# A change to a kernel

A Trainium2 kernel in raw Bass. Each change is traced through the code before it is run; then its result is given, and at the end why.

## The inputs

From the reference program:

~~~python
kernel_name = 'mk_seq_postln_d2_jaxref_r4_d9ccb4'
~~~

The reference program's inputs, by name, type and shape:

~~~text
L0_attn_x: float32 [4, 512, 512]
L0_attn_W_qkv: float32 [512, 3072]
L0_attn_W_out: float32 [2048, 512]
L0_attn_s: float32 [1, 8, 4]
L0_ffn_lut: float32 [16]
L0_ffn_gate_idx: int32 [1376, 512]
L0_ffn_up_idx: int32 [1376, 512]
L0_ffn_down_idx: int32 [512, 1376]
L1_attn_W_Q: float32 [32, 512, 64]
L1_attn_W_K: float32 [8, 512, 64]
L1_attn_W_V: float32 [8, 512, 64]
L1_attn_W_O: float32 [8, 64, 512]
L1_ffn_w_gate_up: float32 [4096, 512]
L1_ffn_w_proj: float32 [512, 2048]
~~~

## The kernel

This version passes the check below. Parts that the changes do not touch are left out, as marked.

~~~python
from contextlib import ExitStack
import concourse.bass as bass
from concourse import mybir
ALU = mybir.AluOpType
ACT = mybir.ActivationFunctionType
AX = mybir.AxisListType
F32 = mybir.dt.float32
F32R = mybir.dt.float32r
BF16 = mybir.dt.bfloat16
U16 = mybir.dt.uint16
I32 = mybir.dt.int32
P = 128
B, L, D = 4, 512, 512
KT = D // P
QT = L // P
# ... lines 16 to 24 left out
INTER = 1376
IT = (INTER + P - 1) // P
LUT = 16
LUT_COLS = 2 * KT * INTER + IT * D
LUT_CHUNKS = 64
LC = LUT_COLS // LUT_CHUNKS
HID = 4 * D
HT = HID // P
Q_COLS = KT * 2 * HID + HT * D
# ... lines 34 to 38 left out
class Shared:
    def __init__(self, nc):
        self.nc = nc
        self.used = []
# ... lines 43 to 45 left out
def stand(s, engine):
    engine.sem_inc(s.stood, 1)
def clear_semaphores(s):
    with s.nc.Block() as block:
        @block.sync
        def _(sp):
            for sem in s.used:
                sp.sem_clear(sem)
# ... lines 54 to 63 left out
def load_and_transpose(s, xT_hi, xT_lo):
    nc = s.nc
    with ExitStack() as ctx:
# ... lines 67 to 72 left out
        block = ctx.enter_context(nc.Block())
        @block.sync
        def _(sp):
            sp.dma_start(s.ident[:], s.ident_d).then_inc(ident_in, 16)
            for b in range(B):
                sp.dma_start(s.x[:, QT * b:QT * (b + 1), :],
                             s.x_d[b].rearrange("(t p) d -> p t d", p=P)).then_inc(x_in[b], 16)
        @block.tensor
        def _(pe):
            pe.wait_ge(ident_in, 16)
            for b in range(B):
                pe.wait_ge(x_in[b], 16)
                for kt in range(KT):
                    n = b * KT + kt
                    if n >= 2:
                        pe.wait_ge(lo_done, n - 1)
                    for t in range(QT):
                        last = nc.tensor.transpose(s.T[:, n % 2, P * t:P * (t + 1)],
                                                   s.x[:, QT * b + t, P * kt:P * (kt + 1)], s.ident[:])
                    last.then_inc(t_ready, 1)
        @block.scalar
        def _(act):
            for n in range(B * KT):
                act.wait_ge(t_ready, n + 1)
                nc.scalar.copy(xT_hi[:, n % KT, L * (n // KT):L * (n // KT + 1)],
                               s.T[:, n % 2, :]).then_inc(hi_done, 1)
        @block.vector
        def _(dve):
            for n in range(B * KT):
                cols = slice(L * (n // KT), L * (n // KT + 1))
                dve.wait_ge(hi_done, n + 1)
                nc.vector.tensor_tensor(xT_lo[:, n % KT, cols], s.T[:, n % 2, :],
                                        xT_hi[:, n % KT, cols].bitcast(F32), ALU.subtract).then_inc(lo_done, 1)
# ... lines 106 to 116 left out
TURNS = {}
# ... lines 118 to 140 left out
def first_attention(s, xT_hi, xT_lo):
    nc = s.nc
    with ExitStack() as ctx:
# ... lines 144 to 220 left out
        block = ctx.enter_context(nc.Block())
        o_bank = (s.O[:], s.S[:, 3, :])
# ... lines 223 to 238 left out
        def _(sp):
            sp.dma_start(cos[:], s.cos_d).then_inc(const_in, 16)
            sp.dma_start(sin[:], s.sin_d).then_inc(const_in, 16)
            sp.dma_start(sink[:], s.sink_d).then_inc(const_in, 16)
            sp.dma_start(lut[:], s.lut_d).then_inc(const_in, 16)
            sp.dma_start(rope_x[:, 0:2 * P], s.window_d).then_inc(const_in, 16)
            sp.dma_start(FULL_RAW, s.wqkv_d[0]).then_inc(raw_in, 16)
            def store(g, c):
                sp.wait_ge(sel_done, SEL + SEL * (CPG * g + c + 1))
                sp.dma_start(s.w32_d[CPG * g + c], wsel[:, c % 2, :]).then_inc(w_stored[c % 2], 16)
            def group(g, before):
                for n in range(CPG):
                    if n == 0:
                        sp.wait_ge(raw_lo, 2 * g + 1)
                        sp.dma_start(raw[:, 0:NPAIR * D].rearrange("p (k n) -> p k n", k=NPAIR),
                                     s.wout_d[g]).then_inc(raw_in, 16)
                    if n == CPG // 2:
                        sp.wait_ge(raw_lo, 2 * g + 2)
                        sp.dma_start(FULL_RAW, s.wqkv_d[g + 1]).then_inc(raw_in, 16)
                    if n >= 2 or before:
                        store(g, n - 2)
                    sp.wait_ge(idx_used[n % 2], CPG // 2 * g + n // 2)
                    sp.dma_start(idx[:, n % 2, :], s.idx_d[CPG * g + n]).then_inc(idx_in[n % 2], 16)
            group(0, False)
            with sp.Fori(1, NKV) as g:
                group(g, True)
            store(NKV, -2)
            store(NKV, -1)
            for i in range(2):
                sp.wait_ge(w_stored[i], 16 * (LUT_CHUNKS // 2))
            sp.wait_ge(raw_in, 16 * (2 * NKV + 1))
        @block.tensor
        def _(pe):
# ... lines 272 to 281 left out
            def transpose_v(g, slot):
                pe.wait_ge(rope_in, count_before(g, slot, ROPE_COLS))
                stand(s, pe)
# ... lines 285 to 295 left out
            def scores(g, m):
# ... lines 297 to 304 left out
                bank = s.S[:, score_bank(m), :]
# ... lines 306 to 309 left out
                nc.tensor.matmul(s.S[:, score_bank(m), lo:(t + 1) * P], ident_bf[:],
# ... lines 311 to 365 left out
            with pe.Fori(1, NKV) as g:
# ... lines 367 to 371 left out
        def _(pool):
# ... lines 373 to 382 left out
            def rotate(g, at, c):
# ... lines 384 to 386 left out
                nc.gpsimd.tensor_tensor(rope_x[r, :], rope_x[r, :], rope_s[r, :], ALU.add).then_inc(rope_r, 1)
# ... lines 388 to 399 left out
            def candidate(g, u):
# ... lines 401 to 411 left out
                stand(s, pool)
                nc.gpsimd.tensor_scalar(out, bit0[:, c % 2, :], lut_step[:, j:j + 1], lut[:, 2 * j:2 * j + 1],
                                        ALU.mult, ALU.add).then_inc(cand_ready, 1)
            def slot(g, n, before, this):
                if this:
                    candidate(g, n)
                for lag, step in ((1, times_sin), (1, times_cos), (2, rotate), (3, rope_rest)):
                    at = rotated(n, lag)
                    if at is not None and this and (at >= 0 or before):
                        step(g, at, turn_at(at))
# ... lines 422 to 426 left out
            for at in (KV_SLOT - UNIT, Q0_SLOT - UNIT):
                for step in (times_sin, times_cos, rotate, rope_rest):
                    step(0, at, turn_at(at))
            for n in range(TILES):
                slot(0, n, False, True)
            with pool.Fori(1, NKV) as g:
# ... lines 433 to 437 left out
        def _(act):
# ... lines 439 to 458 left out
            def exponentials(g, m, before):
# ... lines 460 to 463 left out
                nc.scalar.activation(probs[:, head % 2, t, :], s.S[:, score_bank(m), :], ACT.Exp,
# ... lines 465 to 525 left out
            with act.Fori(1, NKV) as g:
# ... lines 527 to 531 left out
        def _(dve):
# ... lines 533 to 541 left out
            def select(g, c, i, into, other, order):
# ... lines 543 to 547 left out
                stand(s, dve)
# ... lines 549 to 576 left out
            def maximum(g, m):
                head, t = divmod(m, QT)
                dve.wait_ge(s_ready, TILES * g + m + 1)
                nc.vector.reduce_max(mx[:, head % 2, t:t + 1], s.S[:, score_bank(m), :], AX.X).then_inc(mx_done, 1)
# ... lines 581 to 583 left out
            def denominators(g, half):
                head, two = half // 2, slice(half % 2 * 2, half % 2 * 2 + 2)
                dve.wait_ge(es_done, 2 * NH * g + half + 1)
                nc.vector.tensor_tensor(den[:, two], rs[:, head % 2, two], es[:, head % 2, two],
                                        ALU.add).then_inc(den_done, 1)
                dve.wait_ge(den_done, 2 * NH * g + half + 1)
                nc.vector.reciprocal(rden[:, head % 2, two], den[:, two]).then_inc(rden_done, 1)
            def rope_swap(g, at):
# ... lines 592 to 594 left out
                stand(s, dve)
# ... lines 596 to 614 left out
            def add_output(g, n):
                _, b, t = TURNS[n]
                dve.wait_ge(m_ready, turns_before(g, n) + 1)
                xt = s.x[:, QT * (b % B) + t, :]
                nc.vector.tensor_tensor(xt, xt, s.M[:], ALU.add).then_inc(m_free, 1)
            def slot(g, n, before, this):
# ... lines 621 to 630 left out
                if this and n == 3:
                    if before:
                        dve.wait_ge(es_done, 2 * NH * g)
                        stand(s, dve)
# ... lines 635 to 638 left out
                if this and n == 0:
                    if before:
                        dve.wait_ge(nm_ready, TILES * g)
                        stand(s, dve)
# ... lines 643 to 647 left out
                if head is not None and (before if head < 0 else this):
                    rows = slice(HD * (head % 2), HD * (head % 2 + 1))
                    dve.wait_ge(o_low, NH * g + head + 1)
                    nc.vector.tensor_tensor(o32[rows, :], o_bank[head % 2][0:HD, :], o32[rows, :],
                                            ALU.add).then_inc(o_add, 1)
# ... lines 653 to 677 left out
            dve.wait_ge(const_in, 16 * 5)
            pairs = lut[:].rearrange("p (j two) -> p j two", two=2)
            nc.vector.tensor_tensor(lut_step[:], pairs[:, :, 1], pairs[:, :, 0], ALU.subtract).then_inc(lut_diff, 1)
            dve.wait_ge(raw_hi, 1)
            nc.vector.tensor_tensor(wq[1][:].rearrange("p k n -> p (k n)"), raw[:],
                                    wq[0][:].rearrange("p k n -> p (k n)").bitcast(F32),
                                    ALU.subtract).then_inc(raw_lo, 1)
            rope_swap(0, KV_SLOT - UNIT)
            v_split(0, VT_SLOT - UNIT, 2)
            keys_rest(0, KV_SLOT - UNIT)
            rope_swap(0, Q0_SLOT - UNIT)
            for n in range(TILES):
                slot(0, n, False, True)
            with dve.Fori(1, NKV) as g:
                for n in range(TILES):
                    slot(g, n, True, True)
# ... lines 694 to 700 stand in the diff
        self.mv = sb("mv", [P, QT, 2])
        self.var = sb("var", [P, QT])
        self.dev = sb("dev", [P, QT])
        self.rstd = sb("rstd", [P, QT])
        self.stats_done = sem("stats_done")
        self.mv_done = sem("mv_done")
        self.var_done = sem("var_done")
        self.dev_done = sem("dev_done")
        self.rstd_done = sem("rstd_done")
        self.xn_done = sem("xn_done")
        self.kept = sem("kept")
        self.t_ready = sem("t_ready")
        self.t_hi = sem("t_hi")
        self.t_lo = sem("t_lo")
def norm_stats(s, n, x_of, b, dve, half=None):
    nc = s.nc
    tiles = range(QT) if half is None else range(QT // 2 * half, QT // 2 * (half + 1))
    for t in tiles:
        nc.vector.bn_stats(n.stats[:, t, :], x_of(t)).then_inc(n.stats_done, 1)
    for t in tiles:
        dve.wait_ge(n.stats_done, QT * b + t + 1)
        stand(s, dve)
        nc.vector.bn_aggr(n.mv[:, t, :], n.stats[:, t, :]).then_inc(n.mv_done, 1)
    if half != 0:
        dve.wait_ge(n.mv_done, QT * b + QT)
        nc.vector.tensor_scalar(n.var[:], n.mv[:, :, 1], EPS, None, ALU.add).then_inc(n.var_done, 1)
def norm_apply(s, n, x_of, xn, b, dve, half=None):
    nc = s.nc
    if half != 1:
        dve.wait_ge(n.dev_done, b + 1)
        nc.vector.reciprocal(n.rstd[:], n.dev[:]).then_inc(n.rstd_done, 1)
        dve.wait_ge(n.rstd_done, b + 1)
    for t in range(QT) if half is None else range(QT // 2 * half, QT // 2 * (half + 1)):
        nc.vector.tensor_scalar(xn[:, t, :], x_of(t), n.mv[:, t, 0:1], n.rstd[:, t:t + 1],
                                ALU.subtract, ALU.mult).then_inc(n.xn_done, 1)
# ... lines 736 to 741 stand in the diff
        stand(s, pool)
        s.nc.gpsimd.tensor_copy(s.x[:, QT * b + t, :], xn[:, t, :]).then_inc(n.kept, 1)
def norm_scalar(s, n, b, act):
    act.wait_ge(n.var_done, b + 1)
    s.nc.scalar.activation(n.dev[:], n.var[:], ACT.Sqrt).then_inc(n.dev_done, 1)
def transpose_tensor(s, n, xn, b, pe, tiles=range(KT)):
    nc = s.nc
    pe.wait_ge(n.xn_done, QT * b + QT)
    for kt in tiles:
        if kt >= 2:
            pe.wait_ge(n.t_lo, KT * b + kt - 1)
        for t in range(QT):
            last = nc.tensor.transpose(s.T[:, kt % 2, P * t:P * (t + 1)], xn[:, t, P * kt:P * (kt + 1)], s.ident[:])
        last.then_inc(n.t_ready, 1)
def transpose_scalar(s, n, xT, b, act):
    for kt in range(KT):
        act.wait_ge(n.t_ready, KT * b + kt + 1)
        s.nc.scalar.copy(xT[0][:, kt, :], s.T[:, kt % 2, :]).then_inc(n.t_hi, 1)
def transpose_vector(s, n, xT, b, dve):
    for kt in range(KT):
        dve.wait_ge(n.t_hi, KT * b + kt + 1)
        s.nc.vector.tensor_tensor(xT[1][:, kt, :], s.T[:, kt % 2, :], xT[0][:, kt, :].bitcast(F32),
                                  ALU.subtract).then_inc(n.t_lo, 1)
def load_split(s, src, whi, wlo, rounds, cols, name):
    nc = s.nc
    with ExitStack() as ctx:
# ... lines 768 to 771 left out
        block = ctx.enter_context(nc.Block())
        @block.sync
        def _(sp):
            for r in range(rounds):
                if r >= 2:
                    sp.wait_ge(lo_done, r - 1)
                dst, of = src(r, raw[:, r % 2, :])
                sp.dma_start(dst, of).then_inc(raw_in[r % 2], 16)
        @block.scalar
        def _(act):
            for r in range(rounds):
                act.wait_ge(raw_in[r % 2], 16 * (r // 2 + 1))
                nc.scalar.copy(whi(r), raw[:, r % 2, :]).then_inc(hi_done, 1)
        @block.vector
        def _(dve):
            for r in range(rounds):
                dve.wait_ge(hi_done, r + 1)
                nc.vector.tensor_tensor(wlo(r), raw[:, r % 2, :], whi(r).bitcast(F32),
                                        ALU.subtract).then_inc(lo_done, 1)
PPB = Q_PIECES // B
def pieces_of(it):
    return range(max(it, 0) * PPB // IT, (it + 1) * PPB // IT)
def first_ffn(s, whi, wlo):
    nc = s.nc
    gate, up, down = 0, KT * INTER, 2 * KT * INTER
    with ExitStack() as ctx:
        sb = lambda name, shape, dt=F32: ctx.enter_context(nc.sbuf_tensor(name, shape, dt))
        sem = lambda name: ctx.enter_context(nc.semaphore(name))
        n = Norm(nc, ctx, "d")
        xn = sb("d_xn", [P, QT, D])
        xT = [sb(f"d_xT_{m}", [P, KT, L], F32R) for m in ("hi", "lo")]
# ... lines 803 to 813 left out
        silu_done = sem("d_silu_done")
# ... lines 815 to 818 left out
        x_added = sem("d_x_added")
        blocks_in = sem("d_blocks_in")
        blocks_cast = sem("d_blocks_cast")
# ... lines 822 to 828 left out
        block = ctx.enter_context(nc.Block())
        def width(it):
            return min(P, INTER - P * it)
        @block.sync
        def _(sp):
            sp.dma_start(q_raw[:, 0, 0:P], s.blocks_d).then_inc(blocks_in, 16)
            sp.wait_ge(blocks_cast, 1)
            with sp.Fori(0, B) as b:
                for q in range(PPB):
                    sp.wait_ge(q_cast, PPB * b + q + 1)
                    sp.dma_start(q_raw[:, q % 2, :], s.wt_d[PPB * b + q]).then_inc(q_in[q % 2], 16)
                    if q >= 1:
                        sp.wait_ge(q_done, PPB * b + q + 2)
                        stand(s, sp)
                        sp.dma_start(s.wq_d[PPB * b + q - 1], q_t[:, (q - 1) % 2, :]).then_inc(q_out[(q - 1) % 2], 16)
                sp.wait_ge(q_done, PPB * b + PPB + 2)
                stand(s, sp)
                sp.dma_start(s.wq_d[PPB * b + PPB - 1], q_t[:, (PPB - 1) % 2, :]).then_inc(q_out[(PPB - 1) % 2], 16)
            for i in range(2):
# ... lines 848 to 856 stand in the diff
                    return mm3(nc, out, [(whi[:, c:c + w], wlo[:, c:c + w]) for c in cols],
                               [(xT[0][:, kt, :], xT[1][:, kt, :]) for kt in range(KT)])
                def finish(it):
                    k, c = width(it), down + it * D
                    pe.wait_ge(h_lo, IT * b + it + 1)
                    for t in range(QT):
                        tok = slice(P * t, P * (t + 1))
                        last = mm3(nc, s.S[:, t, :], [(h[0][0:k, it % 2, tok], h[1][0:k, it % 2, tok])],
                                   [(whi[0:k, c:c + D], wlo[0:k, c:c + D])], it == 0, it == IT - 1)
                    last.then_inc(down_done, 1)
                def sums(pieces):
                    for q in pieces:
                        pe.wait_ge(q_scaled, PPB * b + q + 1)
                        pe.wait_ge(q_cast, PPB * b + q + 3)
                        nc.tensor.matmul(s.M[:, 0:QP], blocks[:], q_abs[:, q % 2, :],
                                         start=True, stop=True).then_inc(q_sum, 1)
                pe.wait_ge(n.t_lo, KT * b + KT)
                for it in range(IT):
                    w = width(it)
                    sums(pieces_of(it - 1)[0:1])
                    project(s.T[0:w, it % 2, :], gate, it).then_inc(gate_ready, 1)
                    sums(pieces_of(it - 1)[1:])
                    pe.wait_ge(h_done, IT * b + it)
# ... lines 880 to 916 stand in the diff
                    a, t = q_abs[:, par, :], q_t[:, par, :]
                    dve.wait_ge(q_sum, m + 1)
                    nc.vector.tensor_scalar(q_scale[:], s.M[:, 0:QP], 1.0 / GROUP, QUANT_MIN,
                                            ALU.mult, ALU.max).then_inc(q_scaled, 1)
                    dve.wait_ge(q_scaled, m + 2)
                    dve.wait_ge(q_out[par], 16 * (PPB // 2 * b + q // 2))
                    nc.vector.scalar_tensor_tensor(t, q_scale[:], 0.5 + 2.0 ** -9, a,
                                                   ALU.mult, ALU.is_lt).then_inc(q_step, 1)
                    dve.wait_ge(q_step, 4 * m + 1)
                    nc.vector.tensor_tensor(t, t, q_scale[:], ALU.mult).then_inc(q_step, 1)
                    dve.wait_ge(q_step, 4 * m + 2)
                    nc.vector.tensor_tensor(t, t, a, ALU.subtract).then_inc(q_step, 1)
                    dve.wait_ge(q_step, 4 * m + 3)
                    nc.vector.tensor_tensor(t, t, a, ALU.add).then_inc(q_step, 1)
                    dve.wait_ge(q_step, 4 * m + 4)
                    nc.vector.scalar_tensor_tensor(t.bitcast(U16), q_w[:, par, :].bitcast(U16), 0x8000, t.bitcast(U16),
                                                   ALU.bitwise_and, ALU.bitwise_or).then_inc(q_done, 1)
                for it in range(IT):
                    w = width(it)
                    for q in pieces_of(it - 1):
                        quantise(q)
                    dve.wait_ge(silu_done, IT * b + it + 1)
                    dve.wait_ge(up_ready, IT * b + it + 1)
                    nc.vector.tensor_tensor(h32[0:w, :], silu[0:w, :], s.O[0:w, :], ALU.mult).then_inc(h_done, 1)
# ... lines 941 to 951 stand in the diff
        cols = KT * D
        raw = ctx.enter_context(nc.sbuf_tensor("e_raw", [P, 7, cols], F32))
        raw_in = [ctx.enter_context(nc.semaphore(f"e_raw_in{i}")) for i in range(7)]
        summed = ctx.enter_context(nc.semaphore("e_summed"))
        hi_done = ctx.enter_context(nc.semaphore("e_hi_done"))
        lo_done = ctx.enter_context(nc.semaphore("e_lo_done"))
        block = ctx.enter_context(nc.Block())
        slot = [0, 4, 5, 6]
        @block.sync
        def _(sp):
            blocks = [s.w_q_d[g] for g in range(GQ)] + [s.w_k_d, s.w_v_d, s.w_o_d]
            for i, of in enumerate(blocks):
                sp.dma_start(raw[:, i, :].rearrange("p (k n) -> p k n", k=KT), of).then_inc(raw_in[i], 16)
        @block.scalar
        def _(act):
            for i in range(4):
                if i == 0:
                    act.wait_ge(summed, GQ - 1)
                else:
                    act.wait_ge(raw_in[slot[i]], 16)
                nc.scalar.copy(w[0][:, i].rearrange("p k n -> p (k n)"), raw[:, slot[i], :]).then_inc(hi_done, 1)
        @block.vector
        def _(dve):
            dve.wait_ge(raw_in[0], 16)
            for g in range(1, GQ):
                dve.wait_ge(raw_in[g], 16)
                if g > 1:
                    dve.wait_ge(summed, g - 1)
                nc.vector.tensor_tensor(raw[:, 0, :], raw[:, 0, :], raw[:, g, :], ALU.add).then_inc(summed, 1)
            for i in range(4):
                dve.wait_ge(hi_done, i + 1)
                nc.vector.tensor_tensor(w[1][:, i].rearrange("p k n -> p (k n)"), raw[:, slot[i], :],
                                        w[0][:, i].rearrange("p k n -> p (k n)").bitcast(F32),
                                        ALU.subtract).then_inc(lo_done, 1)
E_PAIRS = NKV // 2
E_TILES = NKV * QT
E_TURNS = {2: ("vt", 0, 0), 22: ("xt", 0, 1), 23: ("xt", 1, 1), 24: ("xt", 2, 1), 25: ("xt", 3, 1),
# ... lines 989 to 993 left out
E_FIRST = [("xt", t) for t in range(KT)] + [("pq", 0), ("pk", 0), ("pv", 0)]
E_STATS, E_ROOT, E_NORM = 17, 19, 20
E_TAIL = 17
def e_live(n, before, this, after):
    c = E_TURNS.get(n)
    return c if c and {-1: before, 0: this, 1: after}[c[2]] else None
# ... lines 1000 to 1006 left out
def second_attention(s, w):
    nc = s.nc
    with ExitStack() as ctx:
        sb = lambda name, shape, dt=F32: ctx.enter_context(nc.sbuf_tensor(name, shape, dt))
        sem = lambda name: ctx.enter_context(nc.semaphore(name))
        n = Norm(nc, ctx, "e")
        xn = sb("e_xn", [P, QT, D])
        xT = [sb(f"e_xT_{m}", [P, KT, L], F32R) for m in ("hi", "lo")]
# ... lines 1015 to 1054 left out
        block = ctx.enter_context(nc.Block())
        o_bank = (s.O[:], s.S[:, 3, :])
# ... lines 1057 to 1063 left out
        def _(sp):
            sp.dma_start(causal[:], s.causal_d).then_inc(causal_in, 16)
        @block.tensor
        def _(pe):
            def misc(c, b, index):
                pe.wait_ge(m_free, index)
                if c[0] == "xt":
                    if c[1] == 0:
                        pe.wait_ge(n.xn_done, QT * b + QT)
                    for t in range(QT):
                        last = nc.tensor.transpose(s.M[:, P * t:P * (t + 1)], xn[:, t, P * c[1]:P * (c[1] + 1)],
# ... lines 1075 to 1084 left out
                else:
# ... lines 1086 to 1088 left out
                    last = mm3(nc, s.M[:], [(w[0][:, i, kt, cols], w[1][:, i, kt, cols]) for kt in range(KT)],
                               [(xT[0][:, kt, :], xT[1][:, kt, :]) for kt in range(KT)])
                last.then_inc(m_ready, 1)
            def scores(b, m):
                h, t = divmod(m, QT)
                j, rows = h // 2, slice(HD * (h % 2), HD * (h % 2 + 1))
                bank = s.S[:, m % E_TILES % 3, :]
# ... lines 1096 to 1129 left out
            def slot(b, at, before, this, after):
# ... lines 1131 to 1136 left out
                c = e_live(at, before, this, after)
# ... lines 1138 to 1144 left out
            with pe.Fori(1, B - 1) as b:
# ... lines 1146 to 1152 left out
        def _(pool):
            def slot(b, at, before, this, after):
                if after and at == E_NORM:
                    norm_keep(s, n, xn, b + 1, pool)
                head = head_begins(at, O_LAG + 2, 2)
                if head is not None and (before if head < 0 else this):
                    j = head // 2
                    pool.wait_ge(o_hi, E_PAIRS * b + j + 1)
                    nc.gpsimd.tensor_tensor(o[1][:, j % E_PAIRS, :], o32[:], o[0][:, j % E_PAIRS, :].bitcast(F32),
                                            ALU.subtract).then_inc(o_lo, 1)
            norm_keep(s, n, xn, 0, pool)
            for at in range(E_TILES):
                slot(0, at, False, True, True)
            with pool.Fori(1, B - 1) as b:
                for at in range(E_TILES):
                    slot(b, at, True, True, True)
            for at in range(E_TILES):
                slot(B - 1, at, True, True, False)
            for at in range(E_TAIL):
                slot(B, at, True, False, False)
        @block.scalar
        def _(act):
            def evacuate(c, b, index):
# ... lines 1176 to 1178 left out
                if c[0] == "xt":
                    nc.scalar.copy(xT[0][:, c[1], :], s.M[:]).then_inc(n.t_hi, 1)
# ... lines 1181 to 1186 left out
            def slot(b, at, before, this, after):
# ... lines 1188 to 1198 left out
                if before if m < 0 else this:
# ... lines 1200 to 1203 left out
                    nc.scalar.activation(probs[:, h % 2, t, :], s.S[:, m % E_TILES % 3, :], ACT.Exp,
# ... lines 1205 to 1218 left out
                if after and at == E_ROOT:
                    norm_scalar(s, n, b + 1, act)
                c = e_live(at, before, this, after)
                if c and c[0] != "out":
                    evacuate(c, b + c[2], e_turns_before(b, at))
            norm_scalar(s, n, 0, act)
# ... lines 1225 to 1228 left out
            with act.Fori(1, B - 1) as b:
# ... lines 1230 to 1236 left out
        def _(dve):
            def rest(c, b, index):
# ... lines 1239 to 1242 left out
                if c[0] == "out":
                    xt = s.x[:, QT * b + c[1], :]
                    if c[1] == 0:
                        dve.wait_ge(n.kept, QT * (b + 1))
                        stand(s, dve)
                    nc.vector.tensor_tensor(xt, xt, s.M[:], ALU.add).then_inc(m_free, 1)
                elif c[0] == "xt":
                    dve.wait_ge(n.t_hi, KT * b + c[1] + 1)
                    nc.vector.tensor_tensor(xT[1][:, c[1], :], s.M[:], xT[0][:, c[1], :].bitcast(F32),
# ... lines 1252 to 1271 left out
            def slot(b, at, before, this, after):
# ... lines 1273 to 1283 left out
                if before if m < 0 else this:
                    h, t = divmod(m, QT)
                    bank = s.S[:, m % E_TILES % 3, :]
                    dve.wait_ge(s_ready, E_TILES * b + m + 1)
                    stand(s, dve)
# ... lines 1289 to 1295 left out
                if head is not None and (before if head < 0 else this):
                    rows = slice(HD * (head % 2), HD * (head % 2 + 1))
                    dve.wait_ge(o_low, NKV * b + head + 1)
                    nc.vector.tensor_tensor(o32[rows, :], o_bank[head % 2][0:HD, :], o32[rows, :],
                                            ALU.add).then_inc(o_add, 1)
                if after and at in (E_STATS, E_STATS + 1):
                    norm_stats(s, n, lambda t: s.x[:, QT * (b + 1) + t, :], b + 1, dve, at - E_STATS)
                if after and at in (E_NORM, E_NORM + 1):
                    if at == E_NORM:
                        dve.wait_ge(n.kept, QT * (b + 1))
                    norm_apply(s, n, lambda t: s.x[:, QT * (b + 1) + t, :], xn, b + 1, dve, at - E_NORM)
                c = e_live(at, before, this, after)
# ... lines 1308 to 1317 left out
            norm_vector(s, n, lambda t: s.x[:, t, :], xn, 0, dve)
# ... lines 1319 to 1322 left out
            with dve.Fori(1, B - 1) as b:
# ... lines 1324 to 1329 left out
def load_ternary(s, w):
    nc = s.nc
    rounds, per = Q_PIECES // 8, 8
    with ExitStack() as ctx:
# ... lines 1334 to 1336 left out
        block = ctx.enter_context(nc.Block())
        @block.sync
        def _(sp):
            for r in range(rounds):
                if r >= 2:
                    sp.wait_ge(done, r - 1)
                sp.dma_start(raw[:, r % 2, :].rearrange("p (q n) -> p q n", q=per),
                             s.wq_d[per * r:per * (r + 1)].rearrange("q p n -> p q n")).then_inc(raw_in[r % 2], 16)
        @block.vector
        def _(dve):
            for r in range(rounds):
                dve.wait_ge(raw_in[r % 2], 16 * (r // 2 + 1))
                nc.vector.tensor_copy(w[:, per * QP * r:per * QP * (r + 1)], raw[:, r % 2, :]).then_inc(done, 1)
def last_ffn(s, w):
    nc = s.nc
    proj = KT * 2 * HID
    with ExitStack() as ctx:
# ... lines 1354 to 1360 stand in the diff
        silu = sb("f_silu", [P, L])
        h32 = sb("f_h32", [P, 2, L])
        h = [sb(f"f_h_{m}", [P, 2, L], F32R) for m in ("hi", "lo")]
        square = sb("f_square", [P, L])
        squares = sb("f_squares", [P, L])
        ones = sb("f_ones", [P, 2])
        ms = sb("f_ms", [P, QT])
        rms = sb("f_rms", [P, QT])
        rrms = sb("f_rrms", [P, QT])
        gate_ready = sem("f_gate_ready")
        up_ready = sem("f_up_ready")
        silu_done = sem("f_silu_done")
        h_done = sem("f_h_done")
        h_hi = sem("f_h_hi")
        h_lo = sem("f_h_lo")
        squared = sem("f_squared")
        squares_done = sem("f_squares_done")
        sums_ready = sem("f_sums_ready")
        down_done = sem("f_down_done")
        ms_done = sem("f_ms_done")
        rms_done = sem("f_rms_done")
        rrms_done = sem("f_rrms_done")
        x_added = sem("f_x_added")
        ones_done = sem("f_ones_done")
        stored = sem("f_stored")
        block = ctx.enter_context(nc.Block())
        @block.sync
        def _(sp):
            with sp.Fori(0, B) as b:
                sp.wait_ge(n2.xn_done, QT * b + QT)
                sp.dma_start(s.out_d[b].rearrange("(t p) d -> p t d", p=P), y[:]).then_inc(stored, 16)
# ... lines 1392 to 1400 stand in the diff
                        nc.tensor.matmul(out, lhs, xT[0][:, kt, :], start=kt == 0, stop=False)
                        last = nc.tensor.matmul(out, lhs, xT[1][:, kt, :], start=False, stop=kt == KT - 1)
                    return last
                def finish(it):
                    pe.wait_ge(h_lo, HT * b + it + 1)
                    rhs = w[:, proj + it * D:proj + (it + 1) * D]
                    for t in range(QT):
                        tok = slice(P * t, P * (t + 1))
                        nc.tensor.matmul(s.S[:, t, :], h[0][:, it % 2, tok], rhs, start=it == 0, stop=False)
                        last = nc.tensor.matmul(s.S[:, t, :], h[1][:, it % 2, tok], rhs, start=False,
                                                stop=it == HT - 1)
                    last.then_inc(down_done, 1)
                pe.wait_ge(n.t_lo, KT * b + KT)
                for it in range(HT):
                    project(s.T[:, it % 2, :], P * it).then_inc(gate_ready, 1)
                    pe.wait_ge(h_done, HT * b + it)
# ... lines 1417 to 1433 stand in the diff
                    pool.wait_ge(squares_done, HT * b + it)
                    out = squares if it == 0 else square
                    ins = nc.gpsimd.tensor_tensor(out[:], h32[:, it % 2, :], h32[:, it % 2, :], ALU.mult)
                    ins.then_inc(squared, 1)
                    pool.wait_ge(squared, HT * b + it + 1)
                    if it == 0:
# ... lines 1440 to 1464 stand in the diff
                    if it >= 2:
                        dve.wait_ge(squares_done, HT * b + it - 1)
                    nc.vector.tensor_tensor(h32[:, it % 2, :], silu[:], s.O[:], ALU.mult).then_inc(h_done, 1)
# ... lines 1468 to 1485 stand in the diff
        s.out_d = out
        s.x_d, s.wqkv_d, s.wout_d, s.sink_d = a["x"], a["wqkv"], a["wout"], a["sink"]
        s.lut_d, s.idx_d, s.wt_d = a["lut"], a["idx"], a["w_ternary"]
        s.w_q_d, s.w_k_d, s.w_v_d, s.w_o_d = a["w_q"], a["w_k"], a["w_v"], a["w_o"]
        s.cos_d, s.sin_d, s.ident_d, s.window_d = a["cos"], a["sin"], a["ident"], a["window"]
        s.causal_d, s.blocks_d = a["causal"], a["blocks"]
        s.w32_d = nc.dram_tensor("w32", [LUT_CHUNKS, P, LC], F32).ap()
        s.wq_d = nc.dram_tensor("wq", [Q_PIECES, P, QP], BF16).ap()
        s.stood = ctx.enter_context(nc.semaphore("stood"))
        s.S = ctx.enter_context(nc.psum_tensor("S", [P, QT, L], F32))
        s.T = ctx.enter_context(nc.psum_tensor("T", [P, 2, L], F32))
        s.O = ctx.enter_context(nc.psum_tensor("O", [P, L], F32))
        s.M = ctx.enter_context(nc.psum_tensor("M", [P, L], F32))
        s.x = ctx.enter_context(nc.sbuf_tensor("x", [P, B * QT, D], F32))
        s.ident = ctx.enter_context(nc.sbuf_tensor("ident", [P, P], F32))
        with ExitStack() as c:
# ... lines 1502 to 1525 left out
        else:
            with ExitStack() as c2:
# ... lines 1528 to 1530 left out
                def _(sp):
                    sp.dma_start(out.rearrange("b (t p) d -> p (b t) d", p=P), s.x[:]).then_inc(st, 16)
                    sp.wait_ge(st, 16)
def _lay_out(i):
# ... lines 1535 to 1551 left out
    down = np.zeros((IT * P, D), np.int32)
    down[0:INTER] = i["L0_ffn_down_idx"].T
    idx[:, 2 * KT * INTER:] = down.reshape(IT, P, D).transpose(1, 0, 2).reshape(P, IT * D)
# ... lines 1555 to 1562 left out
    pr = i["L1_ffn_w_proj"].T.reshape(HT, P, D).transpose(1, 0, 2).reshape(P, -1)
# ... lines 1564 to 1589 left out
~~~

## The check

Each version is built for the chip and then run in the instruction-level simulator with its race detector on. The run must end, and the outputs must be finite and agree with the reference within bounds. A version can fail by a data race, a semaphore race, a deadlock, NaN or inf, wrong values, a read of memory that it has not written, or a refusal by the build. The simulator fills memory that was never written with NaN and refuses most reads of bytes that still belong to an earlier tile.

## Change 1, to the kernel above

~~~diff
--- before.py
+++ after.py
@@ -694,7 +694,8 @@
             for n in range(TAIL):
                 slot(NKV, n, True, False)
 class Norm:
-    def __init__(self, nc, ctx, name):
+    def __init__(self, nc, ctx, name, keeps=True):
+        self.keeps = keeps
         sb = lambda n, shape, dt=F32: ctx.enter_context(nc.sbuf_tensor(f"{name}n_{n}", shape, dt))
         sem = lambda n: ctx.enter_context(nc.semaphore(f"{name}n_{n}"))
         self.stats = sb("stats", [P, QT, 6])
@@ -736,6 +737,15 @@
 def norm_vector(s, n, x_of, xn, b, dve):
     norm_stats(s, n, x_of, b, dve)
     norm_apply(s, n, x_of, xn, b, dve)
+NORM_IT = 3
+def norm_between(s, n, xn, b, dve, step, x_of=None):
+    x_of = x_of or (lambda t: s.x[:, QT * b + t, :])
+    if step in (0, 1):
+        norm_stats(s, n, x_of, b, dve, step)
+    if step in (3, 4):
+        if step == 3 and n.keeps:
+            dve.wait_ge(n.kept, QT * b)
+        norm_apply(s, n, x_of, xn, b, dve, step - 3)
 def norm_keep(s, n, xn, b, pool):
     for t in range(QT):
         pool.wait_ge(n.xn_done, QT * b + t + 1)
@@ -848,9 +858,7 @@
                 sp.wait_ge(q_out[i], 16 * (Q_PIECES // 2))
         @block.tensor
         def _(pe):
-            pe.wait_ge(blocks_cast, 1)
-            with pe.Fori(0, B) as b:
-                transpose_tensor(s, n, xn, b, pe)
+            def batch(b, after):
                 def project(out, base, it):
                     w = width(it)
                     cols = [base + kt * INTER + P * it for kt in range(KT)]
@@ -880,37 +888,56 @@
                     project(s.O[0:w, :], up, it).then_inc(up_ready, 1)
                     if it == 1:
                         pe.wait_ge(x_added, QT * b)
+                    if after and it == IT - 1:
+                        pe.wait_ge(silu_done, IT * b + IT)
+                        transpose_tensor(s, n, xn, b + 1, pe, (0, 1))
                     if it >= 1:
                         finish(it - 1)
+                if after:
+                    transpose_tensor(s, n, xn, b + 1, pe, (2, 3))
                 finish(IT - 1)
                 sums(pieces_of(IT - 1))
+            pe.wait_ge(blocks_cast, 1)
+            transpose_tensor(s, n, xn, 0, pe)
+            with pe.Fori(0, B - 1) as b:
+                batch(b, True)
+            batch(B - 1, False)
+        @block.gpsimd
+        def _(pool):
+            norm_keep(s, n, xn, 0, pool)
+            with pool.Fori(1, B) as b:
+                norm_keep(s, n, xn, b, pool)
         @block.scalar
         def _(act):
             act.sem_inc(q_cast, 2)
             act.wait_ge(blocks_in, 16)
             nc.scalar.copy(blocks[:], q_raw[:, 0, 0:P]).then_inc(blocks_cast, 1)
-            with act.Fori(0, B) as b:
-                norm_scalar(s, n, b, act)
-                transpose_scalar(s, n, xT, b, act)
+            def batch(b, after):
                 for it in range(IT):
                     w = width(it)
                     act.wait_ge(gate_ready, IT * b + it + 1)
                     nc.scalar.activation(silu[0:w, :], s.T[0:w, it % 2, :], ACT.Silu).then_inc(silu_done, 1)
                     act.wait_ge(h_done, IT * b + it + 1)
                     nc.scalar.copy(h[0][0:w, it % 2, :], h32[0:w, :]).then_inc(h_hi, 1)
+                    if after and it == IT - 1:
+                        transpose_scalar(s, n, xT, b + 1, act)
                     for q in pieces_of(it):
                         act.wait_ge(q_in[q % 2], 16 * (PPB // 2 * b + q // 2 + 1))
                         act.wait_ge(q_done, PPB * b + q + 1)
                         nc.scalar.copy(q_w[:, q % 2, :], q_raw[:, q % 2, :])
                         nc.scalar.activation(q_abs[:, q % 2, :], q_raw[:, q % 2, :], ACT.Abs).then_inc(q_cast, 1)
+                    if after and it == NORM_IT + 1:
+                        norm_scalar(s, n, b + 1, act)
+            norm_scalar(s, n, 0, act)
+            transpose_scalar(s, n, xT, 0, act)
+            with act.Fori(0, B - 1) as b:
+                batch(b, True)
+            batch(B - 1, False)
         @block.vector
         def _(dve):
             dve.sem_inc(q_scaled, 1)
             dve.sem_inc(q_done, 2)
-            with dve.Fori(0, B) as b:
-                x_of = lambda t: s.x[:, QT * b + t, :]
-                norm_vector(s, n, x_of, xn, b, dve)
-                transpose_vector(s, n, xT, b, dve)
+            def batch(b, after):
                 def quantise(q):
                     par = q % 2
                     m = PPB * b + q
@@ -941,11 +968,22 @@
                     dve.wait_ge(h_hi, IT * b + it + 1)
                     nc.vector.tensor_tensor(h[1][0:w, it % 2, :], h32[0:w, :], h[0][0:w, it % 2, :].bitcast(F32),
                                             ALU.subtract).then_inc(h_lo, 1)
+                    if after:
+                        norm_between(s, n, xn, b + 1, dve, it - NORM_IT)
+                if after:
+                    transpose_vector(s, n, xT, b + 1, dve)
                 for q in pieces_of(IT - 1):
                     quantise(q)
+                dve.wait_ge(n.kept, QT * b + QT)
                 dve.wait_ge(down_done, IT * b + IT)
                 for t in range(QT):
-                    nc.vector.tensor_tensor(x_of(t), xn[:, t, :], s.S[:, t, :], ALU.add).then_inc(x_added, 1)
+                    xt = s.x[:, QT * b + t, :]
+                    nc.vector.tensor_tensor(xt, xt, s.S[:, t, :], ALU.add).then_inc(x_added, 1)
+            norm_vector(s, n, lambda t: s.x[:, t, :], xn, 0, dve)
+            transpose_vector(s, n, xT, 0, dve)
+            with dve.Fori(0, B - 1) as b:
+                batch(b, True)
+            batch(B - 1, False)
 def load_second(s, w):
     nc = s.nc
     with ExitStack() as ctx:
@@ -1354,7 +1392,7 @@
         sb = lambda name, shape, dt=F32: ctx.enter_context(nc.sbuf_tensor(name, shape, dt))
         sem = lambda name: ctx.enter_context(nc.semaphore(name))
         n = Norm(nc, ctx, "f")
-        n2 = Norm(nc, ctx, "f2")
+        n2 = Norm(nc, ctx, "f2", keeps=False)
         xn = sb("f_xn", [P, QT, D])
         y = sb("f_y", [P, QT, D])
         xT = [sb(f"f_xT_{m}", [P, KT, L], F32R) for m in ("hi", "lo")]
@@ -1392,9 +1430,7 @@
             sp.wait_ge(stored, 16 * B)
         @block.tensor
         def _(pe):
-            pe.wait_ge(ones_done, 1)
-            with pe.Fori(0, B) as b:
-                transpose_tensor(s, n, xn, b, pe)
+            def batch(b, after):
                 def project(out, col):
                     for kt in range(KT):
                         lhs = w[:, kt * 2 * HID + col:kt * 2 * HID + col + P]
@@ -1417,17 +1453,27 @@
                     project(s.O[:], HID + P * it).then_inc(up_ready, 1)
                     if it == 1:
                         pe.wait_ge(x_added, QT * b)
+                    if after and it == HT - 1:
+                        pe.wait_ge(silu_done, HT * b + HT)
+                        transpose_tensor(s, n, xn, b + 1, pe, (0, 1))
                     if it >= 1:
                         finish(it - 1)
+                if after:
+                    transpose_tensor(s, n, xn, b + 1, pe, (2, 3))
                 finish(HT - 1)
                 pe.wait_ge(squares_done, HT * (b + 1))
                 for t in range(QT):
                     last = nc.tensor.matmul(s.M[:, 2 * t:2 * t + 2], squares[:, P * t:P * (t + 1)], ones[:],
                                             start=True, stop=True)
                 last.then_inc(sums_ready, 1)
+            pe.wait_ge(ones_done, 1)
+            transpose_tensor(s, n, xn, 0, pe)
+            with pe.Fori(0, B - 1) as b:
+                batch(b, True)
+            batch(B - 1, False)
         @block.gpsimd
         def _(pool):
-            with pool.Fori(0, B) as b:
+            def batch(b, after):
                 pool.wait_ge(sums_ready, b)
                 for it in range(HT):
                     pool.wait_ge(h_done, HT * b + it + 1)
@@ -1440,25 +1486,40 @@
                         pool.sem_inc(squares_done, 1)
                     else:
                         nc.gpsimd.tensor_tensor(squares[:], squares[:], square[:], ALU.add).then_inc(squares_done, 1)
+                    if after and it == NORM_IT + 4:
+                        norm_keep(s, n, xn, b + 1, pool)
+            norm_keep(s, n, xn, 0, pool)
+            with pool.Fori(0, B - 1) as b:
+                batch(b, True)
+            batch(B - 1, False)
         @block.scalar
         def _(act):
-            with act.Fori(0, B) as b:
-                norm_scalar(s, n, b, act)
-                transpose_scalar(s, n, xT, b, act)
+            def batch(b, before, after):
                 for it in range(HT):
                     act.wait_ge(gate_ready, HT * b + it + 1)
                     nc.scalar.activation(silu[:], s.T[:, it % 2, :], ACT.Silu).then_inc(silu_done, 1)
                     act.wait_ge(h_done, HT * b + it + 1)
                     nc.scalar.copy(h[0][:, it % 2, :], h32[:, it % 2, :]).then_inc(h_hi, 1)
+                    if it == NORM_IT + 1:
+                        if after:
+                            norm_scalar(s, n, b + 1, act)
+                        if before:
+                            norm_scalar(s, n2, b - 1, act)
+                if after:
+                    transpose_scalar(s, n, xT, b + 1, act)
                 act.wait_ge(ms_done, b + 1)
                 nc.scalar.activation(rms[:], ms[:], ACT.Sqrt).then_inc(rms_done, 1)
-                norm_scalar(s, n2, b, act)
+            norm_scalar(s, n, 0, act)
+            transpose_scalar(s, n, xT, 0, act)
+            batch(0, False, True)
+            with act.Fori(1, B - 1) as b:
+                batch(b, True, True)
+            batch(B - 1, True, False)
+            norm_scalar(s, n2, B - 1, act)
         @block.vector
         def _(dve):
             nc.vector.memset(ones[:], 1.0).then_inc(ones_done, 1)
-            with dve.Fori(0, B) as b:
-                norm_vector(s, n, lambda t: s.x[:, QT * b + t, :], xn, b, dve)
-                transpose_vector(s, n, xT, b, dve)
+            def batch(b, before, after):
                 for it in range(HT):
                     dve.wait_ge(silu_done, HT * b + it + 1)
                     dve.wait_ge(up_ready, HT * b + it + 1)
@@ -1468,18 +1529,32 @@
                     dve.wait_ge(h_hi, HT * b + it + 1)
                     nc.vector.tensor_tensor(h[1][:, it % 2, :], h32[:, it % 2, :], h[0][:, it % 2, :].bitcast(F32),
                                             ALU.subtract).then_inc(h_lo, 1)
+                    if after:
+                        norm_between(s, n, xn, b + 1, dve, it - NORM_IT)
+                    if before:
+                        norm_between(s, n2, y, b - 1, dve, it - NORM_IT, lambda t: y[:, t, :])
+                if after:
+                    transpose_vector(s, n, xT, b + 1, dve)
                 dve.wait_ge(sums_ready, b + 1)
                 nc.vector.tensor_scalar(ms[:], s.M[:, 0:2 * QT].rearrange("p (t o) -> p t o", o=2)[:, :, 0],
                                         1.0 / HID, RMS_EPS, ALU.mult, ALU.add).then_inc(ms_done, 1)
                 dve.wait_ge(rms_done, b + 1)
                 nc.vector.reciprocal(rrms[:], rms[:]).then_inc(rrms_done, 1)
                 dve.wait_ge(rrms_done, b + 1)
+                dve.wait_ge(n.kept, QT * b + QT)
                 dve.wait_ge(stored, 16 * b)
+                stand(s, dve)
                 for t in range(QT):
-                    nc.vector.scalar_tensor_tensor(y[:, t, :], s.S[:, t, :], rrms[:, t:t + 1], xn[:, t, :],
+                    nc.vector.scalar_tensor_tensor(y[:, t, :], s.S[:, t, :], rrms[:, t:t + 1], s.x[:, QT * b + t, :],
                                                    ALU.mult, ALU.add).then_inc(x_added, 1)
                 dve.wait_ge(x_added, QT * b + QT)
-                norm_vector(s, n2, lambda t: y[:, t, :], y, b, dve)
+            norm_vector(s, n, lambda t: s.x[:, t, :], xn, 0, dve)
+            transpose_vector(s, n, xT, 0, dve)
+            batch(0, False, True)
+            with dve.Fori(1, B - 1) as b:
+                batch(b, True, True)
+            batch(B - 1, True, False)
+            norm_vector(s, n2, lambda t: y[:, t, :], y, B - 1, dve)
 def build(nc, a, out, upto=4):
     with ExitStack() as ctx:
         s = Shared(nc)
~~~

### Trace

1. Hunks, in order.
- `Norm` gets `keeps`; no buffer grows.
- `norm_between` (`NORM_IT = 3`) splits the norm of a later batch into steps 0, 1, 3, 4. It touches `n.stats`, `n.mv`, `n.var`, `n.rstd`, `xn`, `n.kept`.
- `first_ffn` tensor: transposes of batch b+1 move to the end of batch b, in `s.T` banks 0 and 1. A new gpsimd stream runs `norm_keep` into `s.x`.
- `first_ffn` scalar: `transpose_scalar` for b+1 runs at it = IT-1, `norm_scalar` at it = 4.
- `first_ffn` vector: norm b+1 in the loop, transposes after it, residual now `s.x` plus `s.S`.
- `last_ffn`: `n2` has `keeps=False`. The same pipelining applies, plus `n2` of batch b-1 on `y` inside batch b. The pool keeps b+1 at it = 7, and the residual reads `s.x`.

2. Norm counts. IT = 11, HT = 16. Steps 0, 1, 3, 4 fall at it = 3, 4, 6, 7, all inside both loops. For b = 0 the call is batch 1. Half 0 gives `stats_done` 5, 6 and half 1 gives 7, 8, while `mv_done` is awaited at 8 only when `half != 0`, after four `bn_aggr`. `var_done` becomes 2. Scalar's `norm_scalar(s, n, 1, act)` waits for 2, and step 3 waits `dev_done` ≥ 2. Half 1 of the apply uses `n.rstd`, whose completion the same engine awaited at step 3. `n.var` is rewritten only after `dev_done` of the earlier batch was awaited by vector. `n.dev` is rewritten after `var_done` 2, which follows the first reciprocal and its `rstd_done` wait. The counts agree.

3. Is there a cycle around it = 4 in `first_ffn`? Scalar does `pieces_of(4)` and then waits `var_done`. Vector produces it at the end of its it = 4, which needs only `silu_done`, `up_ready` and `h_hi` of it = 4, all issued by scalar or tensor earlier. A piece's `q_done` wait is met by pieces two back. If that piece is quantised at it = 5, vector reaches it without scalar's `norm_scalar`, since `dev_done` is needed only at it = 6. No cycle.

4. Overwrite of `xn`. Readers of batch b are PE transposes, the pool copy, and formerly the residual. Step 3 has `dve.wait_ge(n.kept, QT * b)` with b meaning b+1. For batch 1 that is 4, all copies of batch 0. For batch 3 it is 12, batches 0 to 2. PE's reads ended before `t_ready`, then `t_hi`, which vector awaited in `transpose_vector`. The residual no longer reads `xn`. Covered.

5. Who writes `s.x` before the new residual? `norm_keep` copies after `xn_done` ≥ QT*b+t+1. That increment is on the `tensor_scalar` that read `x_of(t)`, and `bn_stats` reads came earlier and were awaited. The residual in `first_ffn` waits `kept` ≥ QT*b+QT and `down_done`; the last batch needs 16, and `pool.Fori(1, B)` after batch 0 gives 16. The batch b+1 copies touch other tiles of `s.x`. The pool reads and writes SBUF only, legal for that engine.

6. `s.T` in `first_ffn`. Gate 9 is in bank 1, gate 10 in bank 0. Before transposes 0 and 1 stands `pe.wait_ge(silu_done, IT * b + IT)`, 11 for b = 0, so both banks have been read. kt = 2 waits `t_lo` ≥ 5, kt = 3 waits 6: vector's final read of each bank. The next batch opens with `pe.wait_ge(n.t_lo, KT * b + KT)`, 8 for b = 1, before gate 0 writes bank 0. No two engines meet in a bank.

7. Overwrite of `xT`. Up projection 10 is the last reader of both halves. Its `up_ready` gates `h_done` 11, and scalar awaits that before `transpose_scalar`. Vector awaited `up_ready` itself. The Trainium skill's TensorE page says matmuls complete in program order, so gate 10 is finished too. Ordered.

8. Progress at the batch end of `first_ffn`. PE: transposes 0 and 1 (`xn_done` 8 from it = 7), `finish(9)` needs `h_lo` 10, then transpose 2 needs `t_lo` 5. Scalar copies kt 0 and 1 once `h_hi` 11 has been issued. Vector ends it = 10 with `h_lo` 11 and then subtracts kt 0, giving `t_lo` 5. PE goes on with kt 2 and 3, then `finish(10)` and `sums(pieces_of(10))`. Scalar's `pieces_of(10)` come after its four copies, and vector's `quantise` after its four subtracts, so the sums' `q_cast` and `q_scaled` waits are reachable. No stream waits forward.

9. Other carried buffers. `s.O` for up 0 of the next batch: `pe.wait_ge(h_done, IT * b + it)` is 11 at b = 1, it = 0. `s.S` for `finish(0)`: `x_added` ≥ QT*b at it = 1. `h` slots: `up_ready(it)` follows `finish(it-2)` on PE, so the scalar write behind `h_done(it)` is safe. Across the batch edge, up 0 follows `finish(10)`.

10. `last_ffn` pool. `norm_keep(b+1)` after its it = 7 needs `xn_done` QT*(b+1)+4, from vector's it = 7. Vector at it = 7 needs `squares_done` ≥ HT*b+6, already given. Vector at it = 10 needs HT*b+9, produced after the keep, whose inputs exist by then. Progress holds. `h32[:, 0]` at the next batch's it = 0: vector awaited `sums_ready` b+1, which PE issues only after `squares_done` HT*(b+1). `squares` reuse waits `sums_ready` ≥ b.

11. `y` and `n2`. At the end of batch b `y` is written, and `x_added` QT*b+QT is awaited before any `bn_stats` on it. During batch b+1, `n2` runs with index b: steps at it = 3, 4 give `var_done` b+1. Scalar at it = 4 runs `n` for b+2 first, then `n2` for b; vector's increments come in the same order. Step 3 applies `n` and then `n2`, both after both square roots. `keeps=False` avoids a wait on `n2.kept`, which nobody raises. Sync stores after `n2.xn_done` QT*b+QT. Rewriting `y` for batch b waits `stored` ≥ 16*b, all earlier stores. The last norm is outside, with `norm_scalar(s, n2, B - 1, act)` to match. For b = 1 the first index is 0; for the last batch it is 2, then 3. Nothing is skipped.

12. `last_ffn` banks and tail. Gates 14 and 15 use banks 0 and 1; `silu_done` HT*b+HT frees both. `s.M` is read by vector before `ms_done` and is next written after `squares_done` of the following batch, whose `h_done` inputs vector issued later than that read. `s.S` is read after `sums_ready`, which follows `finish(15)` on PE. The new third operand `s.x[:, QT * b + t, :]` is fp32 SBUF beside one PSUM input, legal for VectorE, and `kept` QT*b+QT covers its bytes.

13. Does the missing `stand` before the new `first_ffn` residual matter? `last_ffn` has one after its waits; `first_ffn` has two waits and none. Nothing waits on `stood` in the printed lines, and its purpose is not printed. The gate product `tensor_tensor` of `first_ffn` also follows two waits directly. As ordering, the two waits suffice by themselves. A residue of doubt stays with the builder.

14. Semaphores: each of `kept`, `xn_done`, `t_lo`, `t_hi`, `var_done` and `dev_done` is raised by one engine in order. The arithmetic is unchanged, since the kept copy equals `xn`.

15. Weighing. No step found a fault. The riskiest new access is the early write of `xn` for b+1, closed by `dve.wait_ge(n.kept, QT * b)` with the earlier `t_hi` waits. Next is the transpose into `s.T`, closed by the `silu_done` wait. The forecast is a pass, with the left-out lines and the unexplained `stand` as the remaining risk.

Verdict before the run: it passes the check (chance of passing: 84 in 100).

### Result

The version passed the check.

## Why change 1 passed

A near version deadlocked:

~~~text
DeadlockException: Deadlock detected!
simulate(): machine quiescent with 18 timeline(s) still parked — deadlock:
  Core 0: SP waits for DVE, DVE waits for ACT, ACT waits for SP.
  The program has branches, so an instruction said to be still to come may never run.
  Core 0: SP is stuck at I-8699 (EventSemaphore, just before kernel.py:853): d_q_done (Sem1
~~~

From that version to this one:

~~~diff
--- before.py
+++ after.py
@@ -920,4 +920,6 @@
                     act.wait_ge(h_done, IT * b + it + 1)
                     nc.scalar.copy(h[0][0:w, it % 2, :], h32[0:w, :]).then_inc(h_hi, 1)
+                    if after and it == IT - 1:
+                        transpose_scalar(s, n, xT, b + 1, act)
                     for q in pieces_of(it):
                         act.wait_ge(q_in[q % 2], 16 * (PPB // 2 * b + q // 2 + 1))
@@ -927,6 +929,4 @@
                     if after and it == NORM_IT + 1:
                         norm_scalar(s, n, b + 1, act)
-                if after:
-                    transpose_scalar(s, n, xT, b + 1, act)
             norm_scalar(s, n, 0, act)
             transpose_scalar(s, n, xT, 0, act)
~~~

The likeliest place to break is the end of a batch in `first_ffn`, where scalar serves both next-batch transposes and the last quantiser pieces. Vector runs `transpose_vector(s, n, xT, b + 1, dve)` before `quantise` of `pieces_of(IT - 1)`, and that transpose waits for `n.t_hi`. The protection is `if after and it == IT - 1: transpose_scalar(s, n, xT, b + 1, act)` standing before scalar's piece loop.

The near version put that call after the `it` loop. Scalar then first waits `q_in` for every piece of `pieces_of(10)`. Sync sends piece q only after its previous round's `sp.wait_ge(q_done, PPB * b + q + 2)`, which for the round of piece q-1 means that piece q-2 is quantised. If q-2 also lies in `pieces_of(10)`, which takes at least three pieces there, vector quantises it only after its transposes, and those wait on scalar. This is the message's circle: SP on DVE (`d_q_done`), DVE on ACT (likely `n.t_hi`), ACT on SP (likely `q_in`). The value of `Q_PIECES` is not printed, so the count of three follows from the deadlock. The rule comes from the code: each engine's waits are taken in program order. With the copies first, `t_hi` needs only tensor's transposes and vector's `t_lo`, neither of which waits for these pieces.

The trace in hindsight. The forecast was right. Step 8 decided it: "Scalar's `pieces_of(10)` come after its four copies" is the order that the near version lacked. It closed the tensor, scalar and vector streams but left out sync, whose `q_done` wait before the next load is one side of the reported circle; "No stream waits forward" was thus not fully traced. Step 15 ranked the `xn` write and `s.T` above this place.

Step 11's "both after both square roots" holds, though not through `n.dev_done` alone: before step 3 vector has also awaited `h_hi` of it = 6, which scalar raises after both roots of it = 4.

Step 3 is false in "needs only `silu_done`, `up_ready` and `h_hi`": vector's it = 4 first quantises `pieces_of(3)`, which waits for `q_sum` from tensor and `q_out` from sync. These concern earlier pieces and need nothing from scalar's `norm_scalar`, so its conclusion stands.

The pass settles step 13's doubt about the missing `stand` for the check, not for a chip. Steps 13 and 15 rested partly on left-out lines.

To carry over. When next-batch work is moved to the end of a batch, list each engine's order of that work against its other per-batch duties, the DMA-issuing stream included. Check that no engine waits for late pieces before giving the signal that another engine needs to retire earlier ones.
